# A change to a kernel

A Trainium2 kernel in raw Bass. Each change is traced through the code before it is run; then its result is given, and at the end why.

## The inputs

The reference program's inputs, by name, type and shape:

~~~text
L0_attn_x: float32 [4, 512, 128]
L0_attn_wq: float32 [128, 128]
L0_attn_wk: float32 [128, 128]
L0_attn_wv: float32 [128, 128]
L0_attn_wgq: float32 [128, 64]
L0_attn_wgk: float32 [128, 64]
L0_attn_wgv: float32 [128, 64]
L0_attn_r_out_w: float32 [64, 128]
L0_attn_gate_local_w: float32 [16, 8]
L0_attn_gate_remote_w: float32 [16, 8]
L0_attn_w_out: float32 [128, 128]
L0_ffn_w_gate: float32 [352, 128]
L0_ffn_w_up: float32 [352, 128]
L0_ffn_w_down: float32 [128, 352]
L1_attn_w_q: float32 [128, 1024]
L1_attn_w_k: float32 [128, 1024]
L1_attn_w_v: float32 [128, 1024]
L1_attn_w_u: float32 [1024, 128]
L1_attn_b_u: float32 [128]
L1_ffn_w1_w: float32 [512, 128]
L1_ffn_w1_s: float32 [512]
L1_ffn_w2_w: float32 [512, 128]
L1_ffn_w2_s: float32 [512]
L1_ffn_h1_w: float32 [512, 512]
L1_ffn_h1_s: float32 [512]
L1_ffn_h2_w: float32 [512, 512]
L1_ffn_h2_s: float32 [512]
L1_ffn_w3_w: float32 [128, 512]
L1_ffn_w3_s: float32 [128]
L2_attn_Wqkv: float32 [128, 384]
L2_attn_Wproj: float32 [128, 128]
L2_attn_lambda_q1: float32 [64]
L2_attn_lambda_k1: float32 [64]
L2_attn_lambda_q2: float32 [64]
L2_attn_lambda_k2: float32 [64]
L2_ffn_Wqkv: float32 [6, 128, 3072]
L2_ffn_q_scale: float32 [6, 64]
L2_ffn_k_scale: float32 [6, 64]
L2_ffn_Wo: float32 [6, 1024, 128]
L2_ffn_ln_g: float32 [6, 128]
L2_ffn_ln_b: float32 [6, 128]
L2_ffn_W1: float32 [6, 128, 682]
L2_ffn_b1: float32 [6, 682]
L2_ffn_W2: float32 [6, 341, 128]
L2_ffn_b2: float32 [6, 128]
L3_attn_A: float32 [128, 16, 16]
L3_attn_Bp: float32 [128, 16]
L3_attn_Cp: float32 [128, 16]
L3_attn_Dp: float32 [128]
L3_attn_Wg: float32 [128, 128]
L3_attn_bg: float32 [128]
L3_attn_gamma: float32 [128]
L3_attn_beta: float32 [128]
L3_ffn_wqkv: float32 [2, 128, 1536]
L3_ffn_q_scale: float32 [2, 64]
L3_ffn_k_scale: float32 [2, 64]
L3_ffn_wo: float32 [2, 512, 128]
L3_ffn_ln_g: float32 [2, 128]
L3_ffn_ln_b: float32 [2, 128]
L3_ffn_w1: float32 [2, 128, 682]
L3_ffn_b1: float32 [2, 682]
L3_ffn_w2: float32 [2, 341, 128]
L3_ffn_b2: float32 [2, 128]
~~~

## The kernel

This version passes the check below. Parts that the changes do not touch are left out, as marked.

~~~python
from contextlib import ExitStack
import numpy as np
import concourse.bass as bass
from concourse import mybir
ALU = mybir.AluOpType
ACT = mybir.ActivationFunctionType
F32 = mybir.dt.float32
BF16 = mybir.dt.bfloat16
U32 = mybir.dt.uint32
X = mybir.AxisListType.X
P = 128
BATCH, SEQ, DIM = 4, 512, 128
TILES = BATCH * SEQ // P
# ... lines 14 to 18 left out
        self.sem = stage.sem(name)
        self.per = per
    def at(self, it, k=1):
        return it * self.per + k
# ... lines 23 to 33 left out
        for sem in sems:
# ... lines 35 to 38 left out
    def bank(self, name, shape=(P, 512), dt=F32):
        return self.ctx.enter_context(self.nc.psum_tensor(f"{self.name}_{name}", list(shape), dt))
    def sem(self, name):
        sem = self.ctx.enter_context(self.nc.semaphore(f"{self.name}_{name}"))
# ... lines 43 to 49 left out
        self.clear([e.sem for e in self.events])
def spread(ap, axis, n):
    a = ap.unsqueeze(axis)
    shape = list(a.shape)
    shape[axis] = n
    return a.to_broadcast(shape)
# ... lines 56 to 69 left out
def layer_norm(nc, g, name):
    x, xn, xnT, ident = g["x"], g["xn"], g["xnT"], g["ident"]
    with Stage(nc, name) as st:
        stats = st.sb("stats", [P, TPB, 6])
        mv = st.sb("mv", [P, TPB, 2])
        vare = st.sb("vare", [P, TPB])
        rstd = st.sb("rstd", [P, TPB])
        staged = st.sb("staged", [P, TPB, P])
        turned = st.bank("turned")
        stepped = st.event("stepped", 5)
        rooted = st.event("rooted", 1)
# ... lines 81 to 101 left out
                        pool.tensor_tensor(rstd[:, t:t + 1], vare[:, t:t + 1], g["half"][:, 0:1], ALU.pow).then_inc(rooted.sem, 1)
# ... lines 103 to 112 left out
def combine(nc, g, name):
    x, s, u = g["x"], g["s"], g["u"]
    with Stage(nc, name) as st:
        gated = st.sem("gated")
        product = st.sem("product")
        with nc.Block() as block:
# ... lines 119 to 122 left out
            def _(v):
# ... lines 124 to 126 left out
                v.tensor_tensor(x[:, :, :], x[:, :, :], s[:, :, :], ALU.add)
# ... lines 128 to 135 left out
def transformer(nc, g, dram, name, depth, heads, window, hid, wqkv, qs, ks, wo, ln_g, ln_b, w1, b1, w2, b2):
    HD = 64
    INNER = heads * HD
# ... lines 139 to 145 stand in the diff
    SLOTS = TILES * NG
    TG = depth * SLOTS
    NT = depth * TILES
    ND = 3 if window < HD else 2
    xnT, u, ident, identb = g["xnT"], g["u"], g["ident"], g["identb"]
    LIFT = 2.0 ** 16
    tile_of = lambda G: G // NG
    layer_of = lambda t: t // TILES
    first = lambda t: t % TPB == 0
# ... lines 155 to 168 stand in the diff
    copied = {job: k for k, job in enumerate(job for job in T_list if job[0] not in ("gate", "up"))}
    with Stage(nc, name) as st:
        w_qkv = st.sb("w_qkv", [P, 2, 3 * INNER])
        w_o = st.sb("w_o", [P, 2, heads // 2, DIM])
        w_1 = st.sb("w_1", [P, 2, 2 * hid])
        w_2 = st.sb("w_2", [P, 2, NH, DIM])
        b_1 = st.sb("b_1", [P, 2, 2, NH])
# ... lines 176 to 198 left out
        nmax = st.sb("nmax", [P, 2, 4])
        p = st.sb("p", [P, 2, 4, KEYS])
        pT = st.sb("pT", [P, 2, 4, P])
        rden = st.sb("rden", [P, 2, 4])
        o = st.sb("o", [P, 4, 2, HD])
        oT = st.sb("oT", [P, NG, 4, P])
        stats = st.sb("stats", [P, 6])
        mv = st.sb("mv", [P, 2])
        vare = st.sb("vare", [P, 1])
        rstd = st.sb("rstd", [P, 1])
        ln = st.sb("ln", [P, 2, DIM])
        lnT = st.sb("lnT", [P, P])
        gg = st.sb("gg", [P, NH, P])
        hT = st.sb("hT", [P, NH, P])
        wa = st.bank("wa", [P, 3, 512])
        T = st.bank("T", [P, 2, 512])
        S = st.bank("S", [P, 2, 512])
        misc = st.bank("misc", [P, 512])
        yT, sh2, lnP, fT = (misc[:, i * P:(i + 1) * P] for i in range(4))
# ... lines 218 to 225 left out
        T_up = st.event("T_up")
        T_in = st.event("T_in")
# ... lines 228 to 237 left out
        scored = st.event("scored", 2)
        maxed = st.event("maxed", 2)
        subbed = st.event("subbed", 2)
        exped = st.event("exped", 2)
        weighed = st.event("weighed", 2)
        recip = st.event("recip", 2)
        o_in = st.event("o_in", 2)
# ... lines 245 to 247 left out
        lnd = st.event("lnd", 4)
        rooted = st.event("rooted")
        lnT_up = st.event("lnT_up")
        lnT_in = st.event("lnT_in")
        gelu_in = st.event("gelu_in", NH)
        h_in = st.event("h_in", NH)
# ... lines 254 to 264 left out
        with nc.Block() as block:
            @block.sync
            def _(sp):
# ... lines 268 to 291 left out
                for G in range(TG):
# ... lines 293 to 305 left out
                    if window < HD:
                        sp.dma_start(w1_[0:KEYS], own[HD - window:P]).then_inc(v_moved[G % 2], 16)
                for z in range(2):
                    sp.wait_ge(v_moved[z], ND * 16 * ((TG + 1 - z) // 2))
            @block.gpsimd
            def _(pool):
# ... lines 312 to 315 left out
                for now, turn, ahead, tail, ffn, last in slots():
                    if tail is not None:
                        pool.wait_ge(lnd.sem, lnd.at(tail, 3))
                        pool.tensor_tensor(rstd[:, :], vare[:, :], g["half"][:, 0:1], ALU.pow).then_inc(rooted.sem, 1)
                    if ahead is not None:
                        n = ahead
                        t = tile_of(n)
                        if n % SLOTS == 0:
                            pool.wait_ge(tables.sem, tables.at(layer_of(t), 6))
# ... lines 325 to 330 stand in the diff
                            pool.wait_ge(cosd.sem, cosd.at(n, r + 1))
                            pool.wait_ge(sind.sem, sind.at(n, 2 * r + 2))
                            pool.tensor_tensor(ra[:, n % 2, r], ra[:, n % 2, r], rb[:, n % 2, r], ALU.add).then_inc(roped.sem, 1)
            @block.tensor
            def _(pe):
# ... lines 336 to 342 left out
                def turn_bank(kind, n):
                    j = T_job[kind, n]
                    if j >= 2:
                        was, m = T_list[j - 2]
                        if was == "gate":
                            pe.wait_ge(gelu_in.sem, gelu_in.at(m, NH))
                        elif was == "up":
                            pe.wait_ge(h_in.sem, h_in.at(m, NH))
                        else:
                            pe.wait_ge(T_in.sem, T_in.at(copied[was, m]))
                    return T[:, j % 2, :]
# ... lines 354 to 366 left out
                def score(G):
# ... lines 368 to 388 left out
                def turn_p(G, r):
                    pe.wait_ge(exped.sem, exped.at(G, r + 1))
                    bank = turn_bank(f"p{r}", G)
                    for j in range(4):
                        m = pe.transpose(bank[0:KEYS, j * P:(j + 1) * P], p[:, r, j, :], ident[:, :])
                    m.then_inc(T_up.sem, 1)
# ... lines 395 to 401 left out
                def weigh(G, r):
                    if r == 0:
                        pe.wait_ge(*v_ready(G))
                    pe.wait_ge(T_in.sem, T_in.at(copied[f"p{r}", G]))
                    windows = (v0[:, G % 2], v1[:, G % 2] if window < HD else vn[:, G % RV])
                    for j in range(4):
                        for b in range(2):
                            m = pe.matmul(S[64 * b:64 * b + 64, r, j * VD:(j + 1) * VD], pT[0:KEYS, r, j, 64 * b:64 * b + 64],
                                          windows[b][0:KEYS, 2 * j + r, :], start=True, stop=True, skip_group_check=True)
                    m.then_inc(weighed.sem, 1)
                def turn_o(G):
                    pe.wait_ge(o_in.sem, o_in.at(G, 2))
                    bank = turn_bank("o", G)
                    for j in range(4):
                        m = pe.transpose(bank[:, j * P:(j + 1) * P], o[:, j, :, :].rearrange("p r d -> p (r d)"), ident[:, :])
                    m.then_inc(T_up.sem, 1)
                def mix_heads(t):
                    l = layer_of(t)
                    pe.wait_ge(T_in.sem, T_in.at(copied["o", t * NG + NG - 1]))
# ... lines 421 to 424 left out
                    if t >= 2:
                        pe.wait_ge(tile_done.sem, tile_done.at(t - 2, 2))
# ... lines 427 to 441 stand in the diff
                    if t + 1 < NT:
                        pe.wait_ge(lnT_in.sem, lnT_in.at(t + 1))
                    for c, (at, size) in enumerate(HC):
# ... lines 445 to 484 stand in the diff
                act.activation(resid[64:P, :, 1:SEQ + 1], xnT[64:P, :].rearrange("p (b s) -> p b s", b=BATCH), ACT.Copy).then_inc(resid_in, 1)
                act.wait_ge(zeroed, 4)
# ... lines 487 to 492 left out
                def turned(kind, n):
                    act.wait_ge(T_up.sem, T_up.at(T_job[kind, n]))
                    return T[:, T_job[kind, n] % 2, :]
                def exponentials(G, r):
                    act.wait_ge(subbed.sem, subbed.at(G, r + 1))
                    act.activation(p[:, r].rearrange("p h k -> p (h k)"), p[:, r].rearrange("p h k -> p (h k)"), ACT.Exp).then_inc(exped.sem, 1)
                def norm_turned(t):
                    l = layer_of(t)
                    if t % TILES == 0:
                        act.wait_ge(*w_ready(l))
                    act.wait_ge(lnT_up.sem, lnT_up.at(t))
                    act.activation(lnT[:, :], lnP, ACT.Identity, bias=lnb[:, l % 2, :], scale=lng[:, l % 2, 0:1]).then_inc(lnT_in.sem, 1)
                def copy_p(G, r):
                    act.activation(pT[0:KEYS, r].rearrange("p h k -> p (h k)"), turned(f"p{r}", G)[0:KEYS], ACT.Copy).then_inc(T_in.sem, 1)
                def copy_v(n):
                    act.wait_ge(wa_up.sem, wa_up.at(wa_job["v", n]))
                    act.activation(vn[:, n % RV, :, 0:HD], wa[:, wa_job["v", n] % 3, :].rearrange("p (h d) -> p h d", h=8), ACT.Copy).then_inc(v_in.sem, 1)
                def roots(n):
                    act.wait_ge(floored.sem, floored.at(n, 2))
                    act.activation(logs[:, n % 2], ssq[:, n % 2], ACT.Ln, scale=LIFT).then_inc(logged.sem, 1)
                    act.wait_ge(logged.sem, logged.at(n))
# ... lines 514 to 531 stand in the diff
                        copy_p(now, 1)
                    if ahead is not None:
                        copy_v(ahead)
                    if turn is not None:
                        t, gi = divmod(turn, NG)
                        src = turned("k", turn).rearrange("p (j k) -> p j k", j=4)
                        if not first(t + 1):
                            act.activation(kT[:, (t + 1) % 2, gi, :, 0:window], src[:, :, P - window:P], ACT.Copy)
                        act.activation(kT[:, t % 2, gi, :, window:window + P], src, ACT.Copy).then_inc(T_in.sem, 1)
                    if ahead is not None:
# ... lines 542 to 555 stand in the diff
                v.wait_ge(c_in, 2 * 16)
                def make_tables(l):
# ... lines 558 to 564 left out
                def sums(kind, n):
                    r = 0 if kind == "q" else 1
                    v.wait_ge(squared.sem, squared.at(n, r + 1))
                    v.tensor_reduce(ssq[:, n % 2, r, :], sq[:, r], X, ALU.add).then_inc(summed.sem, 1)
                    v.wait_ge(summed.sem, summed.at(n, r + 1))
                    v.tensor_scalar(ssq[:, n % 2, r, :], ssq[:, n % 2, r, :], 1e-24, None, ALU.max).then_inc(floored.sem, 1)
                def normalise(kind, n):
                    r = 0 if kind == "q" else 1
                    v.wait_ge(inved.sem, inved.at(n))
                    if n:
                        v.wait_ge(sind.sem, sind.at(n - 1, 2 * r + 2))
# ... lines 576 to 589 stand in the diff
                        sums("q", ahead)
                    if last is not None:
                        l, (b, lo) = layer_of(last), columns(last)
                        v.wait_ge(f_up.sem, f_up.at(last))
                        for a in range(2):
# ... lines 595 to 600 stand in the diff
                        b, lo = columns(tail)
                        v.wait_ge(y_up.sem, y_up.at(tail))
# ... lines 603 to 615 stand in the diff
                        v.wait_ge(lnd.sem, lnd.at(tail, 1))
                        v.bn_aggr(mv[:, :], stats[:, :]).then_inc(lnd.sem, 1)
# ... lines 618 to 635 stand in the diff
            @block.scalar
            def _(act):
# ... lines 638 to 652 left out
def transformer32(nc, g, dram, name, depth, heads, hid, wqkv, qs, ks, wo, ln_g, ln_b, w1, b1, w2, b2):
    HD, W = 64, 32
    INNER = heads * HD
    NG = heads // 8
    KEYS = 2 * W
    NB = P // W
    VD = HD + 2
    RV = NG + 4
    HC = [(c, min(P, hid - c)) for c in range(0, hid, P)]
    NH = len(HC)
    HL = HC[-1][1]
    SLOTS = TILES * NG
    TG = depth * SLOTS
    NT = depth * TILES
    ND = 8
    LIFT = 2.0 ** 16
    xnT, u, ident, identb = g["xnT"], g["u"], g["ident"], g["identb"]
    tile_of = lambda G: G // NG
    layer_of = lambda t: t // TILES
    first = lambda t: t % TPB == 0
    def slots():
        part = lambda s, k: (s - k) // NG - 1 if (s - k) % NG == 0 and 0 <= (s - k) // NG - 1 < NT else None
        group = lambda n: n if 0 <= n < TG else None
# ... lines 676 to 679 left out
    wa_job, T_job, T_list = {}, {}, []
    for even, now, turn, mid, ahead, tail, ffn, last in slots():
        for kind, n in [("q", ahead), ("k", ahead)] + [("v", n) for n in values(even, mid, ahead)]:
            if n is not None:
                wa_job[kind, n] = len(wa_job)
        for kind, n in (("q", turn), ("p", now), ("k", turn), ("o", now), ("gate", ffn), ("up", ffn)):
# ... lines 686 to 689 left out
    with Stage(nc, name) as st:
        w_qkv = st.sb("w_qkv", [P, 2, 3 * INNER])
        w_o = st.sb("w_o", [P, 2, heads // 2, DIM])
        w_1 = st.sb("w_1", [P, 2, 2, NH * P])
        w_2 = st.sb("w_2", [P, 2, NH, DIM])
        b_1 = st.sb("b_1", [P, 2, 2, NH])
# ... lines 696 to 718 left out
        nmax = st.sb("nmax", [P, 2, 4])
        p = st.sb("p", [P, 4, 2, KEYS])
        pT = st.sb("pT", [P, 4, P])
        rden = st.sb("rden", [P, 2, 4])
        o = st.sb("o", [P, 4, 2, HD])
        oT = st.sb("oT", [P, NG, 4, P])
        stats = st.sb("stats", [P, 6])
        mv = st.sb("mv", [P, 2])
        vare = st.sb("vare", [P, 1])
        rstd = st.sb("rstd", [P, 1])
        ln = st.sb("ln", [P, DIM])
        lnT = st.sb("lnT", [P, P])
        gg = st.sb("gg", [P, NH, P])
        hT = st.sb("hT", [P, NH, P])
        wa = st.bank("wa", [P, 3, 512])
        T = st.bank("T", [P, 2, 512])
        S = st.bank("S", [P, 2, 512])
        misc = st.bank("misc", [P, 512])
        yT, sh2, lnP, fT = (misc[:, i * P:(i + 1) * P] for i in range(4))
# ... lines 738 to 746 left out
        T_up = st.event("T_up")
# ... lines 748 to 763 left out
        scored = st.event("scored")
        maxed = st.event("maxed")
        subbed = st.event("subbed")
        exped = st.event("exped")
        weighed = st.event("weighed")
        recip = st.event("recip")
        o_in = st.event("o_in")
# ... lines 771 to 773 left out
        lnd = st.event("lnd", 4)
        rooted = st.event("rooted")
        lnT_up = st.event("lnT_up")
        lnT_in = st.event("lnT_in")
        gelu_in = st.event("gelu_in", NH)
        h_in = st.event("h_in", NH)
# ... lines 780 to 790 left out
        with nc.Block() as block:
# ... lines 792 to 864 left out
                        pool.tensor_tensor(rstd[:, :], vare[:, :], g["half"][:, 0:1], ALU.pow).then_inc(rooted.sem, 1)
# ... lines 866 to 876 left out
            def _(pe):
# ... lines 878 to 887 left out
                def turn_bank(kind, n):
                    j = T_job[kind, n]
                    if j >= 2:
                        was, m = T_list[j - 2]
                        if was == "gate":
                            pe.wait_ge(gelu_in.sem, gelu_in.at(m, NH))
                        elif was == "up":
                            pe.wait_ge(h_in.sem, h_in.at(m, NH))
                        else:
                            copied = {"q": qT_in, "k": kT_in, "p": pT_in, "o": oT_in}[was]
                            pe.wait_ge(copied.sem, copied.at(m))
                    return T[:, j % 2, :]
# ... lines 900 to 912 left out
                def score(G):
# ... lines 914 to 935 left out
                def turn_p(G):
                    pe.wait_ge(exped.sem, exped.at(G))
                    bank = turn_bank("p", G)
                    for j in range(4):
                        m = pe.transpose(bank[:, j * P:(j + 1) * P], p[:, j].rearrange("p r k -> p (r k)"), ident[:, :])
                    m.then_inc(T_up.sem, 1)
# ... lines 942 to 948 left out
                def weigh(G):
                    pe.wait_ge(*v_ready(G))
                    pe.wait_ge(pT_in.sem, pT_in.at(G))
                    for j in range(4):
                        for r in range(2):
                            for c in range(NB):
                                rows = slice(64 * r, 64 * r + 64)
                                values = vn[rows, G % RV, r, j, :] if c == 1 + 2 * r else vw[rows, G % 2, c, j, :]
                                m = pe.matmul(S[W * c:W * c + W, r, j * VD:(j + 1) * VD], pT[rows, j, W * c:W * c + W], values,
                                              start=True, stop=True, skip_group_check=True)
                    m.then_inc(weighed.sem, 1)
                def turn_o(G):
                    pe.wait_ge(o_in.sem, o_in.at(G))
                    bank = turn_bank("o", G)
                    for j in range(4):
                        m = pe.transpose(bank[:, j * P:(j + 1) * P], o[:, j, :, :].rearrange("p r d -> p (r d)"), ident[:, :])
                    m.then_inc(T_up.sem, 1)
# ... lines 966 to 982 left out
                def half_up(t, kind):
                    l, half = layer_of(t), int(kind == "gate")
                    pe.wait_ge(lnT_in.sem, lnT_in.at(t, 1))
                    bank = turn_bank(kind, t)
                    for c in range(NH):
                        m = pe.matmul(bank[:, c * P:(c + 1) * P], w_1[:, l % 2, half, c * P:(c + 1) * P], lnT[:, :], start=True, stop=True)
                    m.then_inc(T_up.sem, 1)
                def down(t):
                    l = layer_of(t)
                    pe.wait_ge(h_in.sem, h_in.at(t, NH))
                    for c in range(NH):
                        m = pe.matmul(fT, w_2[:, l % 2, c, :], hT[:, c, :], start=(c == 0), stop=(c == NH - 1))
                    m.then_inc(f_up.sem, 1)
                for even, now, turn, mid, ahead, tail, ffn, last in slots():
                    if now is not None and (not even or last is None):
                        score(now)
# ... lines 999 to 1002 left out
                    if ahead is not None:
                        project("k", ahead)
# ... lines 1005 to 1014 stand in the diff
                            weigh(now)
                        if tail is not None:
                            mix_heads(tail)
                        if now is not None:
                            turn_o(now)
                    else:
                        if now is not None:
                            turn_p(now)
                        if mid is not None:
                            project("v", mid)
                        if now is not None:
                            weigh(now)
# ... lines 1027 to 1040 left out
            def _(act):
# ... lines 1042 to 1050 left out
                def turned(kind, n):
                    act.wait_ge(T_up.sem, T_up.at(T_job[kind, n]))
                    return T[:, T_job[kind, n] % 2, :]
                def exponentials(G):
                    act.wait_ge(subbed.sem, subbed.at(G))
                    act.activation(p.rearrange("p j r k -> p (j r k)"), p.rearrange("p j r k -> p (j r k)"), ACT.Exp).then_inc(exped.sem, 1)
# ... lines 1057 to 1061 left out
                def norm_turned(t):
                    l = layer_of(t)
                    if t % TILES == 0:
                        act.wait_ge(*w_ready(l))
                    act.wait_ge(lnT_up.sem, lnT_up.at(t))
                    act.activation(lnT[:, :], lnP, ACT.Identity, bias=lnb[:, l % 2, :], scale=lng[:, l % 2, 0:1]).then_inc(lnT_in.sem, 1)
                def copy_p(G):
                    act.activation(pT.rearrange("p j k -> p (j k)"), turned("p", G), ACT.Copy).then_inc(pT_in.sem, 1)
                def copy_q(n):
                    act.activation(qT[:, n % 2].rearrange("p j k -> p (j k)"), turned("q", n), ACT.Copy).then_inc(qT_in.sem, 1)
                def copy_k(n):
                    t, gi = divmod(n, NG)
                    b, lo = columns(t)
                    act.activation(kT[:, gi, :, W + lo:W + lo + P], turned("k", n).rearrange("p (j k) -> p j k", j=4), ACT.Copy).then_inc(kT_in.sem, 1)
                def copy_o(G):
                    act.activation(oT[:, G % NG].rearrange("p j k -> p (j k)"), turned("o", G), ACT.Copy).then_inc(oT_in.sem, 1)
                def copy_v(n):
# ... lines 1079 to 1085 stand in the diff
                        act.activation(gg[:, c, :], bank[:, c * P:(c + 1) * P], ACT.Gelu, bias=b_1[:, l % 2, 1, c:c + 1]).then_inc(gelu_in.sem, 1)
                    act.preload_act_table_set("natural_log_exp_and_others")
                act.preload_act_table_set("natural_log_exp_and_others")
                for even, now, turn, mid, ahead, tail, ffn, last in slots():
                    if even:
                        if now is not None:
                            exponentials(now)
                        if ahead is not None:
# ... lines 1094 to 1103 stand in the diff
                            copy_k(turn)
                        if ahead is not None:
                            roots(ahead)
                    else:
                        if ahead is not None:
                            square("q", ahead)
                        if now is not None:
                            exponentials(now)
                        if ahead is not None:
                            square("k", ahead)
                        if now is not None:
                            copy_p(now)
                        if turn is not None:
                            copy_q(turn)
# ... lines 1118 to 1120 left out
                            roots(ahead)
                        if turn is not None:
# ... lines 1123 to 1128 stand in the diff
                        gelus(ffn)
            @block.vector
            def _(v):
# ... lines 1132 to 1191 left out
                def weights(G):
                    scores = S[:, :, 0:4 * KEYS].rearrange("p r (h k) -> p r h k", h=4)
                    v.wait_ge(scored.sem, scored.at(G))
                    v.tensor_reduce(nmax[:, :, :], scores, X, ALU.max).then_inc(maxed.sem, 1)
                    v.wait_ge(maxed.sem, maxed.at(G))
                    v.tensor_tensor(p.rearrange("p j r k -> p r j k"), scores, spread(nmax[:, :, :], 3, KEYS), ALU.subtract).then_inc(subbed.sem, 1)
# ... lines 1198 to 1270 left out
def attention0(nc, g, d, early):
    H, HD, LH, WIN, LAT = 16, 8, 8, 32, 64
    G, LG = H // 4, LH // 4
# ... lines 1274 to 1281 left out
    s, ident, identb, xnT = g["s"], g["ident"], g["identb"], g["xnT"]
    loaded = early.loaded
    wraw, wgraw, wv, wgv, wr, wo, gw, maskq, maskk, masklq, masklk, wff = early.weights
    BL, HID, WGU = 16, 352, 3 * DIM
# ... lines 1286 to 1292 left out
    with Stage(nc, "a0", early.sems) as st:
# ... lines 1294 to 1310 left out
        nmax = st.sb("nmax", [P, 2, G, P])
# ... lines 1312 to 1316 left out
        rden = st.sb("rden", [P, 2, H])
# ... lines 1318 to 1324 left out
        A = st.bank("A", [P, 2, 512])
        B = st.bank("B", [P, 2, 512])
        EF = st.bank("EF", [P, 2, 512])
        T = st.bank("T", [P, 2, 512])
# ... lines 1329 to 1401 left out
        for half in range(HALVES):
# ... lines 1403 to 1809 left out
def ffn0(nc, g, early):
    HID, BL = 352, 16
    HC = [(c, min(P, HID - c)) for c in range(0, HID, P)]
    NH = len(HC)
    HL = HC[-1][1]
    UNITS = TILES // 2
    u, ident, wff = g["u"], g["ident"], early.weights[-1]
# ... lines 1817 to 1824 left out
    with Stage(nc, "f0") as st:
        A = st.sb("A", [P, COLS])
# ... lines 1827 to 1834 left out
        T = st.bank("T", [P, 2, 512])
        G = st.bank("G", [P, 4, 512])
# ... lines 1837 to 1841 left out
        T_up = st.event("T_up")
        T_in = st.event("T_in")
# ... lines 1844 to 1849 left out
        hid = lambda t: A[:, t * HID:(t + 1) * HID]
# ... lines 1851 to 1917 left out
                        pe.wait_ge(T_in.sem, T_in.at(turn_of["up"]))
# ... lines 1919 to 1927 left out
                def down(k):
                    pe.wait_ge(T_in.sem, T_in.at(turn_of[f"h{k}b"]))
                    if k >= 2:
                        pe.wait_ge(y_in.sem, y_in.at(k - 2))
                    for i in range(2):
                        for c, (at, size) in enumerate(HC):
                            m = pe.matmul(Y[:, k % 2, i * P:(i + 1) * P], hqT[0:size, k % 2, c, i * P:(i + 1) * P], wdT[0:size, c, :],
                                          start=(c == 0 and i == 0), stop=(c == NH - 1), skip_group_check=True)
                    m.then_inc(y_up.sem, 1)
# ... lines 1937 to 1952 left out
                def turned(name):
                    j = turn_of[name]
                    act.wait_ge(T_up.sem, T_up.at(j))
                    return T[:, j % 2, :]
# ... lines 1957 to 1974 left out
                    act.activation(wguT[:, k, :], turned(("gate", "up")[k])[:, 0:HID], ACT.Copy).then_inc(T_in.sem, 1)
# ... lines 1976 to 1989 left out
def attention1(nc, g, d, early):
    H, HD = 16, 64
    PAIRS = H // 2
# ... lines 1993 to 1997 left out
    s, ident, xnT = g["s"], g["ident"], g["xnT"]
    loaded = early.loaded
    wq, wk, wv, wu, bu, place2, mask2 = early.weights
    with Stage(nc, "a1", early.sems) as st:
# ... lines 2002 to 2004 left out
        nmax = st.sb("nmax", [P, 2, TPB, 2])
        den = st.sb("den", [P, 2, TPB, 2])
        rden = st.sb("rden", [P, 2, TPB, 2])
# ... lines 2008 to 2011 left out
        oT = st.sb("oT", [P, 2, SEQ])
        A = st.bank("A", [P, 4, 512])
        T = st.bank("T", [P, 2, 512])
# ... lines 2015 to 2045 left out
        scored = st.event("scored", TPB)
        maxed = st.event("maxed", TPB)
        exped = st.event("exped", 2 * TPB)
        T_up = st.event("T_up")
# ... lines 2050 to 2054 left out
        recip = st.event("recip")
        spread_in = st.event("spread_in")
        R_in = st.event("R_in")
        weighed = st.event("weighed")
# ... lines 2059 to 2104 left out
                def turn_p(n, i):
                    c, h = divmod(i, 2)
                    if i == 0:
                        pe.wait_ge(exped.sem, exped.at(n, 2 * TPB))
                    bank = claim(("p", n, i))
                    for kt, at in CHUNKS[c]:
                        for t in range(kt, TPB):
                            m = pe.transpose(bank[:, at + (t - kt) * P:at + (t - kt + 1) * P], p[:, n % 2, h, AT[t] + kt * P:AT[t] + (kt + 1) * P], ident[:, :])
                    m.then_inc(T_up.sem, 1)
# ... lines 2114 to 2166 left out
                def turned(n, i):
                    m = job_of["p", n, i]
                    act.wait_ge(T_up.sem, m + 1)
                    if n >= 2:
                        act.wait_ge(weighed.sem, n - 1)
                    c, h = divmod(i, 2)
                    at = sum(WIDTH[:c])
                    act.activation(pT[:, n % 2, h, at:at + WIDTH[c]], T[:, m % 2, 0:WIDTH[c]], ACT.Copy).then_inc(pa_in.sem, 1)
# ... lines 2175 to 2222 left out
                def turned(n, i):
                    m = job_of["p", n, i]
                    v.wait_ge(T_up.sem, m + 1)
                    if n >= 2:
                        v.wait_ge(weighed.sem, n - 1)
                    c, h = divmod(i, 2)
                    at = sum(WIDTH[:c])
                    v.tensor_copy(pT[:, n % 2, h, at:at + WIDTH[c]], T[:, m % 2, 0:WIDTH[c]]).then_inc(pd_in.sem, 1)
# ... lines 2231 to 2262 left out
def ffn1(nc, g, d):
    HID, C = 512, 4
# ... lines 2265 to 2268 left out
    for kind, b in order:
# ... lines 2270 to 2286 left out
        bank = st.bank("bank", [P, 8, 512])
# ... lines 2288 to 2292 left out
        up = st.sem("up")
# ... lines 2294 to 2396 left out
def attention2(nc, g, d, early):
    HD, NQ, NKV = 8, 32, 8
    GH = NQ // NKV
# ... lines 2400 to 2407 left out
    s, ident, identb, xnT, att = g["s"], g["ident"], g["identb"], g["xnT"], g["u"]
    loaded = early.loaded
    w, wp, lam, cmask, place4 = early.weights
    with Stage(nc, "a2", early.sems) as st:
# ... lines 2412 to 2421 left out
        nmax = st.sb("nmax", [P, 2, TPB, P])
        pt = st.sb("pt", [P, 2, GH, 10 * P])
        oS = st.sb("oS", [P, 2, SEQ])
        rden = st.sb("rden", [P, 2, TPB, GH])
        on = st.sb("on", [P, 2, GH, TPB, HD])
# ... lines 2427 to 2430 left out
        A = st.bank("A", [P, 4, 512])
# ... lines 2432 to 2568 left out
        for kind, u, c in order:
# ... lines 2570 to 2584 left out
        scored = st.event("scored", 8)
        maxed = st.event("maxed", 8)
# ... lines 2587 to 2590 left out
        o_in = st.event("o_in")
        recip = st.event("recip")
# ... lines 2593 to 2657 left out
                def weigh(u):
                    bl, kv = divmod(u, NKV)
                    pe.wait_ge(exped.sem, exped.at(u, 12))
                    bank = claim("weigh", u, 0)
                    for kt in range(TPB):
                        pe.wait_ge(selected.sem, selected.at(u, (1, 2, 4, 3)[kt]))
                        for j in range(GH):
                            m = pe.matmul(bank[32 * j:32 * j + 32, kt * P:SEQ], va[:, kv, kt, bl, :],
                                          pt[:, u % 2, j, START[kt]:START[kt] + (TPB - kt) * P], start=(kt == 0), stop=(kt == TPB - 1),
                                          tile_position=(0, 32 * j), skip_group_check=True)
                    m.then_inc(B_up.sem, 1)
# ... lines 2669 to 2704 left out
                                    act.wait_ge(B_up.sem, job_of["weigh", u - 2, 0] + 1)
# ... lines 2706 to 2814 left out
def attention3(nc, g, d, early):
    N, T, E = 16, 16, 8
    G = DIM // E
    CH = SEQ // T
# ... lines 2819 to 2821 left out
    s, ident, xnT = g["s"], g["ident"], g["xnT"]
    loaded = early.loaded
    A, Bp, Cp, Dp, wg, bg, gam, bet, power, blocks = early.weights
    with Stage(nc, "a3", early.sems) as st:
        gate = st.sb("gate", [P, TILES * P])
        xg = st.sb("xg", [P, T, R])
        V = st.sb("V", [P, T, N])
        W = st.sb("W", [P, N, T + 1])
# ... lines 2830 to 2832 left out
        turned = st.sb("turned", [P, 2, G, P])
# ... lines 2834 to 2837 left out
        Z = st.sb("Z", [P, G, CH + 1, BATCH])
        stats = st.sb("stats", [P, T, 6])
        mv = st.sb("mv", [P, T, 2])
        vare = st.sb("vare", [P, T])
        rstd = st.sb("rstd", [P, T])
        back = st.sb("back", [P, T])
        ln = gate[:, :].rearrange("p (i c) -> p i c", c=DIM)
# ... lines 2845 to 2867 left out
        up = st.event("up")
# ... lines 2869 to 2872 left out
        counted = st.event("counted", T)
        merged = st.event("merged", T)
        safe = st.event("safe")
        rooted = st.event("rooted")
# ... lines 2877 to 3030 left out
                    pool.tensor_tensor(rstd[:, 4 * k:4 * k + 4], vare[:, 4 * k:4 * k + 4], g["half"][:, 0:4], ALU.pow).then_inc(rooted.sem, 1)
# ... lines 3032 to 3108 left out
    x, xn, xnT, s, u, ident = g["x"], g["xn"], g["xnT"], g["s"], g["u"], g["ident"]
    with Stage(nc, name) as st:
        stats = st.sb("stats", [P, TILES, 6])
        mv = st.sb("mv", [P, TILES, 2])
        vare = st.sb("vare", [P, TILES])
        rstd = st.sb("rstd", [P, TILES])
        shift = st.sb("shift", [P, TILES])
        turned = [st.bank(f"turned{b}") for b in range(BATCH)]
# ... lines 3117 to 3119 left out
        counted = st.event("counted", TPB)
        merged = st.event("merged", TPB)
        safe = st.event("safe")
        rooted = st.event("rooted")
# ... lines 3124 to 3166 left out
                        pool.tensor_tensor(rstd[:, cols], vare[:, cols], g["half"][:, 0:TPB], ALU.pow).then_inc(rooted.sem, 1)
# ... lines 3168 to 3206 left out
        self.weights = []
# ... lines 3208 to 3213 left out
def fetch0(early, d):
    H, WIN, LAT, BLK = 16, 32, 64, 64
# ... lines 3216 to 3227 left out
    HID = 352
    NH, FULL = 3, HID // P
    wff = early.sb("wff", [P, 2 * NH * DIM + HID])
    early.weights = [wraw, wgraw, wv, wgv, wr, wo, gw, maskq, maskk, masklq, masklk, wff]
# ... lines 3232 to 3255 left out
    H, HD = 16, 64
# ... lines 3257 to 3263 left out
    early.weights = [wq, wk, wv, wu, bu, place2, mask2]
# ... lines 3265 to 3275 left out
    HD, NKV = 8, 8
# ... lines 3277 to 3281 left out
    early.weights = [w, wp, lam, cmask, place4]
# ... lines 3283 to 3293 left out
    G = DIM // E
# ... lines 3295 to 3306 left out
    early.weights = [A, Bp, Cp, Dp, wg, bg, gam, bet, power, blocks]
# ... lines 3308 to 3364 left out
    half = np.arange(0, 64, 2, dtype=np.float32)
# ... lines 3366 to 3425 left out
    of = np.stack([row // 24, row // 8 % 3], 1)
# ... lines 3427 to 3448 left out
~~~

## The check

Each version is built for the chip and then run in the instruction-level simulator with its race detector on. The run must end, and the outputs must be finite and agree with the reference within bounds. A version can fail by a data race, a semaphore race, a deadlock, NaN or inf, wrong values, a read of memory that it has not written, or a refusal by the build. The simulator fills memory that was never written with NaN and refuses most reads of bytes that still belong to an earlier tile.

## Change 1, to the kernel above

~~~diff
--- before.py
+++ after.py
@@ -139,7 +139,7 @@
     NG = heads // 8
     KEYS = window + HD
     VD = HD + 2
-    RV = NG + 3
+    RV = NG + 5
     HC = [(c, min(P, hid - c)) for c in range(0, hid, P)]
     NH = len(HC)
     HL = HC[-1][1]
@@ -155,14 +155,14 @@
     def slots():
         part = lambda s, k: (s - k) // NG - 1 if (s - k) % NG == 0 and 0 <= (s - k) // NG - 1 < NT else None
         group = lambda n: n if 0 <= n < TG else None
-        for s in range(-2, TG + NG + 2):
-            yield group(s), group(s + 1), group(s + 2), part(s, 0), part(s, 1), part(s, 2)
+        for s in range(-3, TG + NG + 2):
+            yield group(s), group(s + 1), group(s + 3), part(s, 0), part(s, 1), part(s, 2)
     wa_job, T_job, T_list = {}, {}, []
     for now, turn, ahead, tail, ffn, last in slots():
         for kind, n in (("q", ahead), ("k", ahead), ("v", ahead)):
             if n is not None:
                 wa_job[kind, n] = len(wa_job)
-        for kind, n in (("q", turn), ("p0", now), ("p1", now), ("k", turn), ("gate", ffn), ("up", ffn), ("o", now)):
+        for kind, n in (("q", turn), ("p0", now), ("p1", now), ("k", turn), ("o", now), ("gate", ffn), ("up", ffn)):
             if n is not None:
                 T_job[kind, n] = len(T_list)
                 T_list.append((kind, n))
@@ -325,6 +325,8 @@
                         for r in range(2):
                             cos, sin = rot[:, layer_of(t) % 2, 2 * r, t % TPB, :], rot[:, layer_of(t) % 2, 2 * r + 1, t % TPB, :]
                             pool.wait_ge(normed.sem, normed.at(n, r + 1))
+                            if n >= 2:
+                                pool.wait_ge(T_up.sem, T_up.at(T_job["qk"[r], n - 2]))
                             pool.tensor_tensor(ra[:, n % 2, r], qn[:, r], spread(cos, 1, 8), ALU.mult).then_inc(cosd.sem, 1)
                             pool.tensor_tensor(rb[:, n % 2, r, :, 0:32], qn[:, r, :, 32:64], spread(sin[:, 0:32], 1, 8), ALU.mult).then_inc(sind.sem, 1)
                             pool.tensor_tensor(rb[:, n % 2, r, :, 32:64], qn[:, r, :, 0:32], spread(sin[:, 32:64], 1, 8), ALU.mult).then_inc(sind.sem, 1)
@@ -427,15 +429,14 @@
                     for c in range(4 * NG):
                         m = pe.matmul(yT, w_o[:, l % 2, c, :], oT[:, c // 4, c % 4, :], start=(c == 0), stop=(c == 4 * NG - 1))
                     m.then_inc(y_up.sem, 1)
-                def gate_up(t):
-                    l = layer_of(t)
+                def half_up(t, kind):
+                    l, half = layer_of(t), int(kind == "gate")
                     pe.wait_ge(lnT_in.sem, lnT_in.at(t, 1))
-                    for half, kind in ((1, "gate"), (0, "up")):
-                        bank = turn_bank(kind, t)
-                        for c, (at, size) in enumerate(HC):
-                            lo = half * hid + at
-                            m = pe.matmul(bank[0:size, c * P:(c + 1) * P], w_1[:, l % 2, lo:lo + size], lnT[:, :], start=True, stop=True)
-                        m.then_inc(T_up.sem, 1)
+                    bank = turn_bank(kind, t)
+                    for c, (at, size) in enumerate(HC):
+                        lo = half * hid + at
+                        m = pe.matmul(bank[0:size, c * P:(c + 1) * P], w_1[:, l % 2, lo:lo + size], lnT[:, :], start=True, stop=True)
+                    m.then_inc(T_up.sem, 1)
                 def down(t):
                     l = layer_of(t)
                     pe.wait_ge(h_in.sem, h_in.at(t, NH))
@@ -445,40 +446,42 @@
                         m = pe.matmul(fT, w_2[0:size, l % 2, c, :], hT[0:size, c, :], start=(c == 0), stop=(c == NH - 1))
                     m.then_inc(f_up.sem, 1)
                 for now, turn, ahead, tail, ffn, last in slots():
-                    if now is not None:
+                    if now is not None and last is None:
                         score(now)
                     if ahead is not None:
                         project("q", ahead)
-                    if ffn is not None:
-                        pe.wait_ge(lnd.sem, lnd.at(ffn, 4))
-                        pe.transpose(lnP, ln[:, ffn % 2, :], ident[:, :]).then_inc(lnT_up.sem, 1)
-                    if ahead is not None:
                         project("k", ahead)
                     if turn is not None:
                         turn_qk("q", turn)
                     if now is not None:
                         turn_p(now, 0)
+                    if ffn is not None:
+                        pe.wait_ge(lnd.sem, lnd.at(ffn, 4))
+                        pe.transpose(lnP, ln[:, ffn % 2, :], ident[:, :]).then_inc(lnT_up.sem, 1)
                     if ahead is not None:
                         project("v", ahead)
+                    if last is not None:
+                        down(last)
                     if now is not None:
                         turn_p(now, 1)
-                    if last is not None:
-                        down(last)
+                        weigh(now, 0)
+                        weigh(now, 1)
                     if turn is not None:
                         turn_qk("k", turn)
                     if tail is not None:
                         mix_heads(tail)
                     if now is not None:
-                        weigh(now, 0)
-                        weigh(now, 1)
+                        turn_o(now)
+                    if ffn is not None:
+                        half_up(ffn, "gate")
                     if tail is not None:
                         b, lo = columns(tail)
                         pe.wait_ge(x1_in.sem, x1_in.at(tail, 2))
                         pe.transpose(sh2, resid1[:, b, lo:lo + P], ident[:, :]).then_inc(sh2_up.sem, 1)
                     if ffn is not None:
-                        gate_up(ffn)
-                    if now is not None:
-                        turn_o(now)
+                        if now is not None and now + 1 < TG:
+                            score(now + 1)
+                        half_up(ffn, "up")
             @block.scalar
             def _(act):
                 act.activation(resid[0:64, :, 0:SEQ], xnT[0:64, :].rearrange("p (b s) -> p b s", b=BATCH), ACT.Copy).then_inc(resid_in, 1)
@@ -514,18 +517,17 @@
                     act.activation(inv[:, n % 2], logs[:, n % 2], ACT.Exp, scale=-0.5).then_inc(inved.sem, 1)
                 act.preload_act_table_set("natural_log_exp_and_others")
                 for now, turn, ahead, tail, ffn, last in slots():
-                    if now is not None:
-                        exponentials(now, 0)
-                    if ffn is not None:
-                        norm_turned(ffn)
                     if ahead is not None:
                         square("q", ahead)
                     if now is not None:
-                        exponentials(now, 1)
+                        exponentials(now, 0)
                     if turn is not None:
                         act.activation(qT[:, turn % 2].rearrange("p j k -> p (j k)"), turned("q", turn), ACT.Copy).then_inc(T_in.sem, 1)
+                    if ffn is not None:
+                        norm_turned(ffn)
                     if now is not None:
                         copy_p(now, 0)
+                        exponentials(now, 1)
                     if ahead is not None:
                         square("k", ahead)
                     if now is not None:
@@ -542,14 +544,15 @@
                         roots(ahead)
                     if ffn is not None:
                         act.preload_act_table_set("gelu_and_others")
+                    if now is not None:
+                        act.activation(oT[:, now % NG].rearrange("p j k -> p (j k)"), turned("o", now), ACT.Copy).then_inc(T_in.sem, 1)
+                    if ffn is not None:
                         l = layer_of(ffn)
                         bank = turned("gate", ffn)
                         for c, (at, size) in enumerate(HC):
                             act.activation(gg[0:size, c, :], bank[0:size, c * P:(c + 1) * P], ACT.Gelu,
                                            bias=b_1[0:size, l % 2, 1, c:c + 1]).then_inc(gelu_in.sem, 1)
                         act.preload_act_table_set("natural_log_exp_and_others")
-                    if now is not None:
-                        act.activation(oT[:, now % NG].rearrange("p j k -> p (j k)"), turned("o", now), ACT.Copy).then_inc(T_in.sem, 1)
             @block.vector
             def _(v):
                 v.memset(resid[64:P, :, 0:1], 0.0).then_inc(resid_in, 1)
@@ -576,14 +579,27 @@
                     v.scalar_tensor_tensor(out=qn[:, r], in0=spread(inv[:, n % 2, r, :], 2, HD), scalar=LIFT ** 0.5,
                                            in1=wa[:, wa_job[kind, n] % 3, :].rearrange("p (h d) -> p h d", h=8),
                                            op0=ALU.mult, op1=ALU.mult).then_inc(normed.sem, 1)
+                def weights(G, r):
+                    scores = S[:, r, 0:4 * KEYS].rearrange("p (h k) -> p h k", h=4)
+                    v.wait_ge(scored.sem, scored.at(G, r + 1))
+                    v.tensor_reduce(nmax[:, r, :], scores, X, ALU.max).then_inc(maxed.sem, 1)
+                    v.wait_ge(maxed.sem, maxed.at(G, r + 1))
+                    v.tensor_tensor(p[:, r], scores, spread(nmax[:, r, :], 2, KEYS), ALU.subtract).then_inc(subbed.sem, 1)
                 for now, turn, ahead, tail, ffn, last in slots():
                     if now is not None:
-                        for r in range(2):
-                            scores = S[:, r, 0:4 * KEYS].rearrange("p (h k) -> p h k", h=4)
-                            v.wait_ge(scored.sem, scored.at(now, r + 1))
-                            v.tensor_reduce(nmax[:, r, :], scores, X, ALU.max).then_inc(maxed.sem, 1)
-                            v.wait_ge(maxed.sem, maxed.at(now, r + 1))
-                            v.tensor_tensor(p[:, r], scores, spread(nmax[:, r, :], 2, KEYS), ALU.subtract).then_inc(subbed.sem, 1)
+                        weights(now, 0)
+                    if ffn is not None:
+                        v.wait_ge(rooted.sem, rooted.at(ffn))
+                        v.tensor_scalar(ln[:, ffn % 2, :], sh2, mv[:, 0:1], rstd[:, 0:1], ALU.subtract, ALU.mult).then_inc(lnd.sem, 1)
+                    if last is not None:
+                        l, j = layer_of(last), T_job["up", last]
+                        v.wait_ge(T_up.sem, T_up.at(j))
+                        for c, (at, size) in enumerate(HC):
+                            v.wait_ge(gelu_in.sem, gelu_in.at(last, c + 1))
+                            v.scalar_tensor_tensor(out=hT[0:size, c, :], in0=T[0:size, j % 2, c * P:(c + 1) * P], scalar=b_1[0:size, l % 2, 0, c:c + 1],
+                                                   in1=gg[0:size, c, :], op0=ALU.add, op1=ALU.mult).then_inc(h_in.sem, 1)
+                    if now is not None:
+                        weights(now, 1)
                     if ahead is not None:
                         if ahead % SLOTS == 0:
                             make_tables(layer_of(tile_of(ahead)))
@@ -595,6 +611,13 @@
                             rows, cols = slice(64 * a, 64 * a + 64), slice(lo + a, lo + a + P)
                             v.scalar_tensor_tensor(out=resid[rows, b, cols], in0=fT[rows], scalar=b_2[rows, l % 2, :],
                                                    in1=resid1[rows, b, cols], op0=ALU.add, op1=ALU.add).then_inc(tile_done.sem, 1)
+                    if now is not None:
+                        for r in range(2):
+                            out = S[:, r, 0:4 * VD].rearrange("p (h d) -> p h d", h=4)
+                            v.wait_ge(weighed.sem, weighed.at(now, r + 1))
+                            v.reciprocal(rden[:, r, :], out[:, :, HD]).then_inc(recip.sem, 1)
+                            v.wait_ge(recip.sem, recip.at(now, r + 1))
+                            v.tensor_tensor(o[:, :, r, :], out[:, :, 0:HD], spread(rden[:, r, :], 2, HD), ALU.mult).then_inc(o_in.sem, 1)
                     if ahead is not None:
                         sums("k", ahead)
                     if tail is not None:
@@ -603,13 +626,8 @@
                         for a in range(2):
                             rows, cols = slice(64 * a, 64 * a + 64), slice(lo + a, lo + a + P)
                             v.tensor_tensor(resid1[rows, b, cols], yT[rows], resid[rows, b, cols], ALU.add).then_inc(x1_in.sem, 1)
-                    if now is not None:
-                        for r in range(2):
-                            out = S[:, r, 0:4 * VD].rearrange("p (h d) -> p h d", h=4)
-                            v.wait_ge(weighed.sem, weighed.at(now, r + 1))
-                            v.reciprocal(rden[:, r, :], out[:, :, HD]).then_inc(recip.sem, 1)
-                            v.wait_ge(recip.sem, recip.at(now, r + 1))
-                            v.tensor_tensor(o[:, :, r, :], out[:, :, 0:HD], spread(rden[:, r, :], 2, HD), ALU.mult).then_inc(o_in.sem, 1)
+                    if ahead is not None:
+                        normalise("q", ahead)
                     if tail is not None:
                         v.wait_ge(sh2_up.sem, sh2_up.at(tail))
                         v.bn_stats(stats[:, :], sh2).then_inc(lnd.sem, 1)
@@ -618,18 +636,7 @@
                         v.wait_ge(lnd.sem, lnd.at(tail, 2))
                         v.tensor_scalar(vare[:, :], mv[:, 1:2], LN_EPS, None, ALU.add).then_inc(lnd.sem, 1)
                     if ahead is not None:
-                        normalise("q", ahead)
                         normalise("k", ahead)
-                    if tail is not None:
-                        v.wait_ge(rooted.sem, rooted.at(tail))
-                        v.tensor_scalar(ln[:, tail % 2, :], sh2, mv[:, 0:1], rstd[:, 0:1], ALU.subtract, ALU.mult).then_inc(lnd.sem, 1)
-                    if ffn is not None:
-                        l, j = layer_of(ffn), T_job["up", ffn]
-                        v.wait_ge(T_up.sem, T_up.at(j))
-                        for c, (at, size) in enumerate(HC):
-                            v.wait_ge(gelu_in.sem, gelu_in.at(ffn, c + 1))
-                            v.scalar_tensor_tensor(out=hT[0:size, c, :], in0=T[0:size, j % 2, c * P:(c + 1) * P], scalar=b_1[0:size, l % 2, 0, c:c + 1],
-                                                   in1=gg[0:size, c, :], op0=ALU.add, op1=ALU.mult).then_inc(h_in.sem, 1)
         plained = st.sem("plained")
         back_up = st.sem("back_up")
         with nc.Block() as block:
@@ -1005,10 +1012,10 @@
                     if turn is not None:
                         turn_qk("q", turn)
                     if even:
+                        if now is not None:
+                            turn_p(now)
                         if last is not None:
                             down(last)
-                        if now is not None:
-                            turn_p(now)
                         if turn is not None:
                             turn_qk("k", turn)
                         if now is not None:
@@ -1079,7 +1086,6 @@
                     act.wait_ge(wa_up.sem, wa_up.at(wa_job["v", n]))
                     act.activation(vn[:, n % RV, :, :, 0:HD], wa[:, WA["v"], :].rearrange("p (j r d) -> p r j d", j=4, r=2), ACT.Copy).then_inc(v_in.sem, 1)
                 def gelus(t):
-                    act.preload_act_table_set("gelu_and_others")
                     l = layer_of(t)
                     bank = turned("gate", t)
                     for c in range(NH):
@@ -1094,10 +1100,10 @@
                             square("q", ahead)
                         if turn is not None:
                             copy_q(turn)
+                        if now is not None:
+                            copy_p(now)
                         if ahead is not None:
                             square("k", ahead)
-                        if now is not None:
-                            copy_p(now)
                         if mid is not None:
                             copy_v(mid)
                         if turn is not None:
@@ -1123,6 +1129,7 @@
                             copy_k(turn)
                     if ffn is not None:
                         norm_turned(ffn)
+                        act.preload_act_table_set("gelu_and_others")
                     if now is not None:
                         copy_o(now)
                     if ffn is not None:
~~~

### Trace

1. Hunks in order.
 - `RV` goes from NG+3 to NG+5 (depth of `vn`).
 - `slots()` starts at -3 and `ahead` becomes s+3. In `T_job`, `o` moves before `gate` and `up`.
 - Pool adds a wait on `T_up` of job q/k of n-2, before writing `ra[:, n % 2, r]`.
 - PE: `gate_up` is split into `half_up`. The order is now score, q, k, turn q, turn p0, lnP, v, down, turn p1, weigh, turn k, mix, turn o, gate, sh2, score(now+1), up.
 - ACT is reordered, and the `oT` copy now precedes the gelus.
 - Vector: `weights` becomes a helper, `ln` and `hT` move to the next slot, and `o` moves earlier.
 - `transformer32`: `down` and `turn_p` swap on PE, `copy_p` and `square("k")` swap on ACT, and the gelu preload moves before `copy_o`.

2. Value of NG. `down(t)` waits `lnT_in.at(t + 1)`. `last` = t falls at s = 2+(t+1)NG and `ffn` = t+1 at s = 1+(t+2)NG. These coincide for NG = 1, while for NG = 2 the wait would precede its producer on the same queues. The passing code therefore uses NG = 1 here: at slot s, now = s, turn = s+1, ahead = s+3, tail = s-1, ffn = s-2, last = s-3.

3. T jobs. A full slot lists q, p0, p1, k, o, gate, up. PE issues turn q, p0, p1, k, o, `half_up` gate, up: the same order. ACT increments `T_in` for q, p0, p1, k, o, matching `copied`. At s = TG-1, turn is absent and the list is p0, p1, o, gate, up; at s = TG it is gate, up. Each bank reuse waits for the reader of j-2. Examples are q on `gelu_in` of the previous gate, p0 on `h_in` of the previous up, and at s = TG, up on `h_in` of the previous up. The counts agree.

4. Is score issued exactly once per group? The early call needs `ffn` at s, and the skip needs `last` at s+1, which is the same tile. The first ffn is at s = 2: it issues score(3), and slot 3 has last = 0 and skips. Slots 0 to 2 have last None and issue 0, 1, 2. At s = TG-1, `now + 1 < TG` stops the call. Once each.

5. Can score(now+1) overwrite S while Vector reads it? `turn_o(now)` ahead of it on PE waits `o_in.at(now, 2)`, after Vector's last S read. Its qT and the newest columns of its kT come from turn = now+1, whose ACT copies precede the `oT` copy. The inside of `score` is left out. Its operands do not depend on anything ACT does later in that slot, so no cycle appears in the printed order. `p[:, r]` is rewritten only after `scored`, which follows `turn_p(now-1)` on PE, where matmuls complete in order.

6. A possible cycle: p0 in slot s waits `h_in(last)`, which Vector now produces in slot s. Vector first does `weights(now, 0)` (score already issued), then `ln` (waits `rooted(ffn)`, Pool's previous slot), then `hT` (waits `T_up` up and the gelus, both previous slot). None needs p0. PE's lnP transpose waits `lnd.at(ffn, 4)`, already done by then. `down` waits `lnT_in(ffn)`; ACT reaches it after square q, exp 0 and the q copy, all fed by earlier PE work. No cycle.

7. The `misc` bank holds yT, sh2, lnP and fT. The Trainium skill's PSUM page says two engines on one bank and quadrant collide even at different bytes.
 - lnP write: after `lnd.at(ffn, 4)`, so Vector's sh2 read is done.
 - fT write: after `lnT_in.at(t + 1)`, so ACT's lnP read is done.
 - yT write: `tile_done.at(t - 2, 2)` covers the fT read. At s = 2, tail = 1 and no such wait exists, but `turn_p(now, 1)` waits `exped.at(now, 2)`, and ACT runs `norm_turned` before `exponentials(now, 1)`.
 - sh2 write: after `x1_in`.
 Every pair is ordered, at the ends too: slot TG+2 has only `down`, long after the last lnP read.

8. LN scalars held one slot longer. `lnd` counts for tile 0 are 1, 2, 3, then 4 in the next slot, and tile 1 starts at 5. `mv` is read by `ln` before `bn_aggr` of the next tail. Pool overwrites `rstd` only after `lnd.at(tail, 3)`, which is beyond the previous tile's fourth increment. Closed.

9. `gg`, `hT`, `oT`, `lnT`. The gelus of ffn wait for the gate job, which PE issues after `down(last)`, after `h_in(last)`, so `gg` is free. `hT` is written after `T_up` up(last), issued after the previous `down`. The `oT` copy waits for turn o, after `mix_heads(tail)`. `lnT` is rewritten after lnP, itself after the previous up matmuls.

10. Rope depth. `ra` slot n%2 was last read by turn n-2 = s+1, the turn of this very slot, and Pool waits its T job. First case: s = -1, n = 2, job q/k 0, which exists. PE's turn k needs `roped(s+1)`, made two trips ago, and not this Pool iteration. Vector's `normalise` waits `sind(n-1)`, made from the previous trip. PE's early `project("k")` reuses wa after `normalise k` of the previous slot; that normalise waits only for earlier PE, ACT and Pool work. No cycle.

11. `vn`. Writing n = s+3 with RV = 6 replaces group s-3, whereas before s+2 with RV = 4 replaced s-2. `project("v")` follows `weigh(s-1)` on PE, which passed `v_ready(s-1)`, so the DMAs and weighs of s-3 and s-2 are behind it. The added storage is two groups. The `vn` declaration and the space total are left out.

12. `kT` and `qT`. The k copy of turn s+1 writes the window of slot s%2, which score(s) reads. `turn_qk("k")` comes after score(s) on PE and ACT waits its `T_up`. Closed. Copy under the gelu set: the skill's ScalarE page says copy is in every set, and `norm_turned` precedes the load.

13. `transformer32`. `turn_p` before `down` keeps T order, since `down` uses no T bank. `down` already waited `h_in`, the same event a p job behind "up" would need. Whether Vector asks for `f_up` before `weights(now)`, or sums k before `hT`, lies in lines left out. The printed part shows no cycle.

14. Forecast: no fault is found. The riskiest new access is score(now+1) into S while Vector finishes group now, closed by `pe.wait_ge(o_in.sem, o_in.at(G, 2))` in `turn_o`. The remaining doubt is the unseen Vector order in `transformer32` and the space for `vn`.

Verdict before the run: it passes the check (chance of passing: 80 in 100).

### Result

The version passed the check. It also gave the right result on a Trainium2 chip.

## Why change 1 passed

A near version failed with a data race:

~~~text
RaceCondition: Single-core race (core 0)
WRITE(t3_vn) without proper synchronization with prior op READ(t3_vn) that updates t3_v_moved1 to 16, but this WRITE only waited on t3_v_moved1 >= 0 since its last clear or decrement (128 increments before that are not counted). The prior op is SDMA packets on HWDGE queue of SP (qSPDynamicHW) engines 0,1,2,3,4,5,6,7,8,9,10,11,12,13,14,15 (#1737 on engine 0).
[cut]
~~~

From that version to this one:

~~~diff
--- before.py
+++ after.py
@@ -140,5 +140,5 @@
     KEYS = window + HD
     VD = HD + 2
-    RV = NG + 3
+    RV = NG + 5
     HC = [(c, min(P, hid - c)) for c in range(0, hid, P)]
     NH = len(HC)
~~~

The tightest place is the depth of `vn`. `ahead` moves from s+2 to s+3, so ACT's `copy_v` writes `vn[:, n % RV]` one slot earlier relative to the DMAs that read it. With NG = 1, group G's DMAs likely read the entries of G and G-1 (their source lines are mostly left out), and `weigh(G, r)` reads `vn[:, G % RV]` too, so entry m is in use until both `weigh` of m and the DMAs of m+1 finish.

In slot s, `project("v", ahead)` follows `weigh(now, ...)` of slot s-1, whose `pe.wait_ge(*v_ready(G))`, with the same wait in the weigh of the slot before (the groups alternate between two semaphores), orders the DMAs up to group s-1. `RV = NG + 5` makes n = s+3 replace entry s-3, last read by group s-2.

The near version differs only in `RV = NG + 3`. There n = s+3 replaces entry s-1, still read by group s's DMAs, which nothing has awaited. The message fits: an SP-queue read of `t3_vn` raising `t3_v_moved1` to 16, while the write had waited only for `t3_v_moved1 >= 0`. The likely pair is n = 4 in slot 1 over entry 0, against group 1's DMA: only group 0, on the other semaphore, was awaited. The rule comes from the code and the message. The Trainium skill's DMA page adds that only the full completion count shows a DMA finished.

The trace in hindsight. The forecast was right. Step 11 decided it: with RV = 6 entry s-3 is replaced, and the DMAs of s-3 and s-2 lie behind `weigh(s-1)`; the recount agrees.

Step 6 overstates once: "already done by then". For tile 0, at s = 2, `last` is None and p0's bank wait is on the `oT` copy, so nothing makes `lnd` reach 4 beforehand. PE may really wait, harmlessly, since Vector needs only slot 1's `rooted` and the issued score. The same holds from s = TG-1 on: there p0's bank wait is on `gelu_in`, and from s = TG there is no p0, so the `lnd` wait may again be a real one, and again Vector needs nothing from PE's later work.

Steps 5, 10, 11 and 13 lean on left-out lines: `score`, the waits of `project`, `v_ready`, and Vector's order in `transformer32`. The result settles the doubts about that order and about space for `vn`.

To carry over. When a software pipeline computes a ring-buffered tile one slot further ahead, recount the ring depth against the last DMA that reads each entry, including the next group's DMA, and name the wait already passed for that group's own semaphore.
